# A change to a kernel

A Trainium2 kernel in Tile for eight cores. Each change is traced through the code before it is run; then its result is given, and at the end why.

## The inputs

From the reference program:

~~~python
kernel_name = 'mk_xattn_ffn_d2_seqx_r4_ba8db4'
~~~

The reference program's inputs, by name, type and shape, before any split over the cores:

~~~text
x: bfloat16 [4, 512, 512]
ctx_2048: bfloat16 [4, 512, 512]
mask_Bx1xS2_ff0: bfloat16 [4, 1, 512]
L0_ffn_Wsh_up: bfloat16 [2, 512, 256]
L0_ffn_Wsh_down: bfloat16 [2, 256, 512]
L0_ffn_Wrt_up: bfloat16 [16, 512, 256]
L0_ffn_Wrt_down: bfloat16 [16, 256, 512]
L0_ffn_W_router: bfloat16 [512, 16]
L1_xattn_Wq: bfloat16 [512, 2048]
L1_xattn_Wk: bfloat16 [512, 2048]
L1_xattn_Wv: bfloat16 [512, 2048]
L1_xattn_Wo: bfloat16 [2048, 512]
L1_ffn_W1: bfloat16 [2048, 512]
L1_ffn_W2: bfloat16 [512, 2048]
L1_ffn_W3: bfloat16 [2048, 512]
~~~

## The kernel

This version passes the check below.

~~~python
import functools
import numpy as np
import ml_dtypes
from concourse import bass, mybir
from concourse.libnrt import (
    TRN2_NUM_CORES_PER_NODE,
    PhysicalAddress,
    get_dma_mask_from_physical,
    logical_to_physical_core_id,
)
from concourse.kernels.custom_comms.operand import DstId, remote_transfer
F32 = mybir.dt.float32
I32 = mybir.dt.int32
BF = mybir.dt.bfloat16
AX = mybir.AxisListType
AL = mybir.AluOpType
AF = mybir.ActivationFunctionType
GROUPS = [list(range(8))]
NODE = TRN2_NUM_CORES_PER_NODE
PAIR_SPEC = ("core_a", "core_b")
ALL_SPEC = ("core_a", "core_b", "hbm")
def input_shard_spec():
    return {
        "x": (PAIR_SPEC, "hbm", None),
        "ctx_2048": (PAIR_SPEC, None, None),
        "mask_Bx1xS2_ff0": (PAIR_SPEC, None, None),
        "L1_xattn_Wk": (None, "hbm"),
        "L1_xattn_Wv": (None, "hbm"),
        "L1_ffn_W1": (ALL_SPEC, None),
        "L1_ffn_W2": (ALL_SPEC, None),
        "L1_ffn_W3": (ALL_SPEC, None),
    }
def _hadamard(n):
    h = np.array([[1.0]], dtype=np.float32)
    while h.shape[0] < n:
        h = np.block([[h, h], [h, -h]])
    return h
@functools.cache
def _same_arms():
    return [logical_to_physical_core_id(g, 0, trn_type="TRN2") for g in range(NODE)] == [
        logical_to_physical_core_id(g, 1, trn_type="TRN2") for g in range(NODE)
    ]
def _arm_target(arm, rank):
    lg = arm.logical % NODE
    tgt = lg - lg % 8 + rank
    phys = logical_to_physical_core_id(tgt, arm.node_id_4 & 1, trn_type="TRN2")
    mask = get_dma_mask_from_physical(arm.pa.phys, phys)
    pa = PhysicalAddress.from_phys(phys)
    return DstId(rid=pa.rid, pnc=pa.pnc), [e for e in range(16) if mask >> e & 1]
def kernel(tc, ins, outs):
    nc = tc.nc
    out = outs[0]
    n_arms = NODE if _same_arms() else 4 * NODE
    ident_d = nc.inline_tensor(np.eye(128, dtype=np.float32).astype(ml_dtypes.bfloat16), name="ident_b")
    had_d = nc.inline_tensor(_hadamard(128).astype(ml_dtypes.bfloat16), name="had128")
    sel = np.zeros((16, 16, 128), np.float32)
    for e in range(16):
        sel[e, e, :] = 1.0
    sel_d = nc.inline_tensor(sel.astype(ml_dtypes.bfloat16), name="sel16")
    from contextlib import ExitStack
    with ExitStack() as st:
        C = st.enter_context(tc.sbuf_pool(name="const", bufs=1))
        wk2 = st.enter_context(tc.sbuf_pool(name="work", bufs=2))
        wk4 = st.enter_context(tc.sbuf_pool(name="work4", bufs=4))
        OV = st.enter_context(tc.sbuf_pool(name="ov", bufs=1))
        turns = {}
        def ov(name, shape, dtype, off):
            return OV.tile(shape, dtype, name=name, tag="%s_%d" % (name, off), offset=off)
        def rot(name, shape, dtype, off, n, size):
            k = turns.get(name, 0)
            turns[name] = k + 1
            return OV.tile(shape, dtype, name=name, tag="%s_%d" % (name, k), offset=off + (k % n) * size)
        KB = 1024
        pmm = st.enter_context(tc.psum_pool(name="pmm", bufs=4))
        ptr = st.enter_context(tc.psum_pool(name="ptr", bufs=2))
        pac = st.enter_context(tc.psum_pool(name="pac", bufs=2))
        ET = mybir.EngineType
        st.enter_context(tc.manual_schedule(engines={ET.PE, ET.Pool, ET.SP}))
        early = ExitStack()
        early.enter_context(tc.manual_schedule(engines={ET.PE, ET.Pool, ET.SP, ET.Activation, ET.DVE}))
        x_bf = ov("x_bf", [128, 2, 512], BF, 90 * KB)
        nc.sync.dma_start(out=x_bf[:], in_=ins["x"][0].rearrange("(t p) f -> p t f", p=128))
        identb = C.tile([128, 128], BF, name="identb")
        nc.scalar.dma_start(out=identb[:], in_=ident_d[:])
        ctx = ov("ctx", [128, 4, 512], BF, 48 * KB)
        nc.sync.dma_start(out=ctx[:], in_=ins["ctx_2048"][0].rearrange("(t p) f -> p t f", p=128))
        wk_src = ins["L1_xattn_Wk"][:].rearrange("(c p) f -> p c f", p=128)
        wv_src = ins["L1_xattn_Wv"][:].rearrange("(c p) f -> p c f", p=128)
        Wk = [C.tile([128, 4, 512], BF, name="Wk%d" % i, tag="wkv%d" % i) for i in range(2)]
        Wv = [C.tile([128, 4, 512], BF, name="Wv%d" % i, tag="wkv%d" % (2 + i)) for i in range(2)]
        nc.sync.dma_start(out=Wk[0][:], in_=wk_src[:, :, 0:512])
        nc.sync.dma_start(out=Wk[1][:], in_=wk_src[:, :, 512:1024])
        nc.sync.dma_start(out=Wv[0][:], in_=wv_src[:, :, 0:512])
        nc.sync.dma_start(out=Wv[1][:], in_=wv_src[:, :, 512:1024])
        pid = nc.sync.partition_id()
        hb = nc.sync.snap(pid % 2)
        warm = C.tile([128, 512], BF, name="warm")
        nc.vector.memset(warm[:], 0.0)
        nhalf = C.tile([128, 1], F32, name="nhalf")
        nc.gpsimd.memset(nhalf[:], -0.5)
        ones2 = C.tile([2, 128], F32, name="ones2")
        nc.gpsimd.memset(ones2[:], 1.0)
        amall = C.tile([2, 8, 1], F32, name="amall")
        Kown = C.tile([128, 8, 512], BF, name="Kown")
        Vown = C.tile([128, 4, 1024], BF, name="Vown")
        Kpeer = C.tile([128, 8, 512], BF, name="Kpeer")
        Vpeer = C.tile([128, 4, 1024], BF, name="Vpeer")
        ccA = tc.collective(replica_groups=GROUPS, shared_outs=[amall[:], Kpeer[:], Vpeer[:]], sems=2)
        cc = ccA.__enter__()
        bias_b = ov("bias_b", [128, 512], BF, 114 * KB)
        nc.scalar.dma_start(out=bias_b[:], in_=ins["mask_Bx1xS2_ff0"][0, 0].partition_broadcast(128))
        def ln_a(xt):
            s6 = wk4.tile([128, 6], F32, name="s6")
            nc.vector.bn_stats(out=s6[:], in_=xt)
            mv = wk4.tile([128, 2], F32, name="mv")
            nc.vector.bn_aggr(out=mv[:], in_=s6[:])
            rs = wk4.tile([128, 1], F32, name="rs")
            ve = wk4.tile([128, 1], F32, name="ve")
            nc.vector.tensor_scalar(out=ve[:], in0=mv[:, 1:2], scalar1=1e-5, scalar2=None, op0=AL.add)
            nc.gpsimd.tensor_tensor(out=rs[:], in0=ve[:], in1=nhalf[:], op=AL.pow)
            return mv, rs
        def normed(xt, mr, dst):
            nc.vector.tensor_scalar(
                out=dst, in0=xt, scalar1=mr[0][:, 0:1], scalar2=mr[1][:], op0=AL.subtract, op1=AL.mult
            )
        def ln_pre(xt):
            mr = ln_a(xt)
            xn = wk2.tile([128, 512], BF, name="xn")
            normed(xt, mr, xn[:])
            return xn
        def transpose4(src, dst):
            pt = ptr.tile([128, 4, 128], BF, name="pt")
            for c in range(4):
                nc.tensor.transpose(pt[:, c, :], src[:, c * 128 : (c + 1) * 128], identb[:])
            nc.vector.tensor_copy(out=dst, in_=pt[:])
        def ln_post(xn, nm):
            xT = C.tile([128, 4, 128], BF, name="xT" + nm)
            transpose4(xn, xT[:])
            return xT
        pw_ = pac.tile([128, 512], F32, name="acc")
        for i in range(9):
            nc.tensor.matmul(pw_[:], lhsT=warm[:, 0:128], rhs=warm[:], start=True, stop=True)
        identf = C.tile([128, 128], F32, name="identf")
        nc.vector.tensor_copy(out=identf[:], in_=identb[:])
        y = ov("y", [128, 2, 512], F32, 60 * KB)
        am = C.tile([128, 2], F32, name="am")
        s6 = [wk4.tile([128, 6], F32, name="s6") for _ in range(2)]
        st_ = [
            (wk4.tile([128, 2], F32, name="mv"), wk4.tile([128, 1], F32, name="rs")) for _ in range(2)
        ]
        ve = [wk4.tile([128, 1], F32, name="ve") for _ in range(2)]
        for t in range(2):
            nc.vector.bn_stats(out=s6[t][:], in_=x_bf[:, t, :])
        for t in range(2):
            nc.vector.bn_aggr(out=st_[t][0][:], in_=s6[t][:])
        for t in range(2):
            nc.vector.tensor_scalar(out=ve[t][:], in0=st_[t][0][:, 1:2], scalar1=1e-5, scalar2=None, op0=AL.add)
            nc.gpsimd.tensor_tensor(out=st_[t][1][:], in0=ve[t][:], in1=nhalf[:], op=AL.pow)
        nc.vector.tensor_reduce(
            out=am[:, 1:2], in_=ctx[:], axis=AX.XY, op=AL.max, apply_absolute_value=True
        )
        for t in range(2):
            normed(x_bf[:, t, :], st_[t], y[:, t, :])
        nc.vector.tensor_reduce(out=am[:, 0:1], in_=y[:], axis=AX.XY, op=AL.max, apply_absolute_value=True)
        ctxT = ov("ctxT", [128, 4, 512], BF, 68 * KB)
        for c in range(4):
            pt = ptr.tile([128, 4, 128], BF, name="pt")
            for kt in range(4):
                nc.tensor.transpose(pt[:, kt, :], ctx[:, kt, c * 128 : (c + 1) * 128], identb[:])
            nc.scalar.copy(ctxT[:, c, :], pt[:].rearrange("p a b -> p (a b)"))
        def k_head(h):
            p = pmm.tile([128, 512], F32, name="mm")
            for c in range(4):
                nc.tensor.matmul(
                    p[:], lhsT=Wk[h // 4][:, c, (h % 4) * 128 : (h % 4 + 1) * 128], rhs=ctxT[:, c, :],
                    start=c == 0, stop=c == 3,
                )
            nc.scalar.copy(Kown[:, h, :], p[:])
        def v_part(i):
            hf, kt = i // 4, i % 4
            p = pmm.tile([128, 512], F32, name="mm")
            for c in range(4):
                nc.tensor.matmul(
                    p[:], lhsT=ctxT[:, c, kt * 128 : (kt + 1) * 128], rhs=Wv[hf][:, c, :],
                    start=c == 0, stop=c == 3,
                )
            nc.scalar.copy(Vown[:, kt, hf * 512 : (hf + 1) * 512], p[:])
        for h in range(3):
            k_head(h)
        pam = pac.tile([2, 128], F32, name="acc")
        nc.tensor.matmul(pam[:], lhsT=am[:], rhs=identf[:], start=True, stop=True)
        amloc = C.tile([2, 1], F32, name="amloc")
        nc.vector.tensor_reduce(out=amloc[:], in_=pam[:], axis=AX.X, op=AL.max)
        inc = cc.remote_dma_broadcast_einops(
            amall[:], amloc[:], remote_sem=cc.sems[0], repeat="R p f -> S p R f"
        )
        cc.wait_inc(cc.sems[0], inc, acquire=[amall[:]])
        xb = ov("xb", [128, 2, 512], F32, 64 * KB)
        for t in range(2):
            nc.gpsimd.tensor_tensor(out=xb[:, t, :], in0=x_bf[:, t, :], in1=bias_b[:], op=AL.add)
        k_head(3)
        gm = C.tile([2, 1], F32, name="gm")
        nc.vector.tensor_reduce(out=gm[:], in_=amall[:].rearrange("p a b -> p (a b)"), axis=AX.X, op=AL.max)
        gd = C.tile([2, 2], F32, name="gd")
        nc.vector.tensor_scalar(out=gd[:], in0=identf[0:2, 0:2], scalar1=gm[:, 0:1], scalar2=None, op0=AL.mult)
        pg = pac.tile([128, 2], F32, name="acc")
        nc.tensor.matmul(pg[:], lhsT=ones2[:], rhs=gd[:], start=True, stop=True)
        gb = C.tile([128, 2], F32, name="gb")
        nc.vector.tensor_scalar(out=gb[:], in0=pg[:], scalar1=1e-12, scalar2=None, op0=AL.max)
        rg = C.tile([128, 2], F32, name="rg")
        nc.vector.reciprocal(rg[:], gb[:])
        VK = float(2 ** 20 + 1)
        sv = C.tile([128, 2], F32, name="sv")
        nc.vector.tensor_scalar(out=sv[:], in0=rg[:], scalar1=448.0, scalar2=None, op0=AL.mult)
        inv = C.tile([128, 1], F32, name="inv")
        nc.vector.tensor_scalar(
            out=inv[:], in0=gb[:, 0:1], scalar1=gb[:, 1:2], scalar2=1.0 / (448.0 * 448.0), op0=AL.mult, op1=AL.mult
        )
        gate = ov("gate", [2, 18, 1024], BF, 0)
        nc.vector.tensor_copy(out=gate[:, :, 0], in_=amall[:, 0:1, 0].to_broadcast([2, 18]))
        wup, wdn = [], []
        def load_expert(i):
            u = rot("wu", [128, 4, 256], BF, 0, 8, 2 * KB)
            d = rot("wd", [128, 2, 512], BF, 16 * KB, 10, 2 * KB)
            srcu = ins["L0_ffn_Wsh_up"][i] if i < 2 else ins["L0_ffn_Wrt_up"][i - 2]
            srcd = ins["L0_ffn_Wsh_down"][i] if i < 2 else ins["L0_ffn_Wrt_down"][i - 2]
            nc.sync.dma_start(out=u[:], in_=srcu.rearrange("(c p) f -> p c f", p=128))
            nc.sync.dma_start(out=d[:], in_=srcd.rearrange("(c p) f -> p c f", p=128))
            wup.append(u)
            wdn.append(d)
        load_expert(0)
        Wr = C.tile([128, 4, 16], BF, name="Wr")
        nc.sync.dma_start(out=Wr[:], in_=ins["L0_ffn_W_router"][:].rearrange("(c p) f -> p c f", p=128))
        W13 = ov("W13", [128, 2, 2, 512], BF, 52 * KB)
        nc.sync.dma_start(out=W13[:, 0], in_=ins["L1_ffn_W1"][:].rearrange("(t p) f -> p t f", p=128))
        load_expert(1)
        nc.sync.dma_start(out=W13[:, 1], in_=ins["L1_ffn_W3"][:].rearrange("(t p) f -> p t f", p=128))
        W2 = ov("W2", [64, 2048], BF, 56 * KB)
        nc.sync.dma_start(out=W2[:], in_=ins["L1_ffn_W2"][:])
        had = C.tile([128, 128], BF, name="had")
        nc.sync.dma_start(out=had[:], in_=had_d[:])
        selt = C.tile([16, 16, 128], BF, name="selt")
        nc.sync.dma_start(out=selt[:], in_=sel_d[:])
        for i in range(2, 8):
            load_expert(i)
        Wq = C.tile([128, 2, 4, 1024], BF, name="Wq")
        wq_src = ins["L1_xattn_Wq"][:].rearrange("(c p) f -> p c f", p=128)
        for s, off in ((0, hb * 1024), (1, (1 - hb) * 1024)):
            nc.sync.dma_start(out=Wq[:, s], in_=wq_src[:, :, bass.ds(off, 1024)])
        ctxq = ov("ctxq", [128, 4, 512], BF, 72 * KB)
        xq = ov("xq", [128, 2, 512], BF, 92 * KB)
        M0 = float(1.5 * 2 ** 14)
        def q_scale(src, k):
            z = rot("qz", [128, 512], F32, 98 * KB, 3, 2 * KB)
            nc.scalar.activation(z[:], src, AF.Copy, scale=sv[:, k : k + 1])
            return z
        def q_pool(z):
            t1 = rot("qt", [128, 512], F32, 110 * KB, 2, 2 * KB)
            nc.scalar.mul(t1[:], z[:], VK)
            d = rot("qd", [128, 512], F32, 104 * KB, 3, 2 * KB)
            nc.gpsimd.tensor_tensor(out=d[:], in0=t1[:], in1=z[:], op=AL.subtract)
            nc.gpsimd.tensor_tensor(out=d[:], in0=t1[:], in1=d[:], op=AL.subtract)
            return d
        def q_dve(z):
            d = rot("qd", [128, 512], F32, 104 * KB, 3, 2 * KB)
            nc.vector.scalar_tensor_tensor(
                out=d[:], in0=z[:], scalar=VK, in1=z[:], op0=AL.mult, op1=AL.subtract
            )
            nc.vector.scalar_tensor_tensor(
                out=d[:], in0=z[:], scalar=VK, in1=d[:], op0=AL.mult, op1=AL.subtract
            )
            return d
        def q_fin(d, dst):
            nc.vector.tensor_scalar(out=dst, in0=d[:], scalar1=M0, scalar2=M0, op0=AL.add, op1=AL.subtract)
            nc.vector.tensor_scalar(out=dst, in0=dst, scalar1=448.0, scalar2=-448.0, op0=AL.min, op1=AL.max)
        xqT = ov("xqT", [128, 2, 4, 128], BF, 94 * KB)
        def q_round(z):
            return [
                lambda d: nc.vector.scalar_tensor_tensor(
                    out=d[:], in0=z[:], scalar=VK, in1=z[:], op0=AL.mult, op1=AL.subtract
                ),
                lambda d: nc.vector.scalar_tensor_tensor(
                    out=d[:], in0=z[:], scalar=VK, in1=d[:], op0=AL.mult, op1=AL.subtract
                ),
            ]
        def q_dve2(z0, z1, dst0, dst1):
            d = [rot("qd", [128, 512], F32, 104 * KB, 3, 2 * KB) for _ in range(2)]
            for k in range(2):
                for z_, d_ in ((z0, d[0]), (z1, d[1])):
                    q_round(z_)[k](d_)
            for d_, o in ((d[0], dst0), (d[1], dst1)):
                nc.vector.tensor_scalar(out=o, in0=d_[:], scalar1=M0, scalar2=M0, op0=AL.add, op1=AL.subtract)
            for o in (dst0, dst1):
                nc.vector.tensor_scalar(out=o, in0=o, scalar1=448.0, scalar2=-448.0, op0=AL.min, op1=AL.max)
        z3 = q_scale(ctx[:, 3, :], 1)
        zx = q_scale(y[:, 0, :], 0)
        d3 = q_pool(z3)
        k_head(4)
        z0 = q_scale(ctx[:, 0, :], 1)
        q_dve2(zx, z0, xq[:, 0, :], ctxq[:, 0, :])
        k_head(5)
        d2 = q_pool(q_scale(ctx[:, 2, :], 1))
        k_head(6)
        z1 = q_scale(ctx[:, 1, :], 1)
        k_head(7)
        v_part(0)
        v_part(1)
        q_fin(d3, ctxq[:, 3, :])
        transpose4(xq[:, 0, :], xqT[:, 0])
        zy = q_scale(y[:, 1, :], 0)
        q_dve2(z1, zy, ctxq[:, 1, :], xq[:, 1, :])
        v_part(2)
        v_part(3)
        q_fin(d2, ctxq[:, 2, :])
        v_part(4)
        x1 = C.tile([128, 2, 512], F32, name="x1")
        def l0_mm(t):
            p = pac.tile([128, 512], F32, name="acc")
            for n, c in enumerate((0, 3, 1, 2)):
                nc.tensor.matmul(p[:], lhsT=xqT[:, t, c, :], rhs=ctxq[:, c, :], start=n == 0, stop=n == 3)
            nc.vector.scalar_tensor_tensor(
                out=x1[:, t, :], in0=p[:], scalar=inv[:, 0:1], in1=xb[:, t, :], op0=AL.mult, op1=AL.add
            )
        xn0 = [None, None]
        l0_mm(0)
        mr = ln_a(x1[:, 0, :])
        transpose4(xq[:, 1, :], xqT[:, 1])
        xn0[0] = wk2.tile([128, 512], BF, name="xn")
        normed(x1[:, 0, :], mr, xn0[0][:])
        v_part(5)
        l0_mm(1)
        xn0[1] = ln_pre(x1[:, 1, :])
        v_part(6)
        v_part(7)
        for arm in tc.SwitchCoreId([mybir.EngineType.Pool], n=n_arms):
            dst, eng = _arm_target(arm, (arm.logical % 8) ^ 1)
            eng = eng[: len(eng) // 2 * 2]
            half = len(eng) // 2
            kv_inc = 2 * half
            tr = []
            for es, s_, d_ in ((eng[:half], Kown, Kpeer), (eng[half:], Vown, Vpeer)):
                tr.append(
                    remote_transfer(
                        dst_ids=[dst], dma_engine_mask=sum(1 << e for e in es),
                        remote_sem=cc.sems[1].sem,
                        src=s_[:].rearrange("p a b -> p (a b)"), dst=d_[:].rearrange("p a b -> p (a b)"),
                    )
                )
            cc.remote_dma_fused(tr)
        cc.wait_inc(cc.sems[1], kv_inc, acquire=[Kpeer[:], Vpeer[:]])
        ccA.__exit__(None, None, None)
        wsend = ov("wsend", [128, 3, 1024], BF, 84 * KB)
        def w13_T(w):
            pt = ptr.tile([128, 4, 2, 128], BF, name="pt")
            for c in range(4):
                for hh in range(2):
                    nc.tensor.transpose(pt[:, c, hh, :], W13[:, w, hh, c * 128 : (c + 1) * 128], identb[:])
            nc.scalar.copy(wsend[:, w, :], pt[:].rearrange("p a b c -> p (a b c)"))
        w2t = ov("w2t", [128, 1024], BF, 96 * KB)
        def w2_T():
            pt = ptr.tile([128, 16, 64], BF, name="pt")
            for a in range(16):
                nc.tensor.transpose(pt[:, a, :], W2[:, a * 128 : (a + 1) * 128], identb[0:64, 0:64])
            nc.scalar.copy(w2t[:], pt[:].rearrange("p a b -> p (a b)"))
        gT = C.tile([16, 256], BF, name="gT")
        gates = {}
        def router(t):
            pl = ptr.tile([128, 16], F32, name="pt")
            for c in range(4):
                nc.tensor.matmul(pl[:], lhsT=xT0[t][:, c, :], rhs=Wr[:, c, :], start=c == 0, stop=c == 3)
            lg = wk2.tile([128, 16], F32, name="lg")
            nc.vector.tensor_copy(out=lg[:], in_=pl[:])
            m8 = wk2.tile([128, 8], F32, name="m8")
            nc.vector.max(out=m8[:], in_=lg[:])
            nm = wk2.tile([128, 1], F32, name="nm")
            nc.vector.tensor_scalar(out=nm[:], in0=m8[:, 0:1], scalar1=-1.0, scalar2=None, op0=AL.mult)
            ex = wk2.tile([128, 16], F32, name="ex")
            sm = wk2.tile([128, 1], F32, name="sm")
            nc.scalar.activation(ex[:], lg[:], AF.Exp, bias=nm[:, 0:1], accum_out=sm[:])
            rsm = wk2.tile([128, 1], F32, name="rsm")
            nc.vector.reciprocal(rsm[:], sm[:])
            g1 = wk2.tile([128, 16], F32, name="g1")
            nc.vector.scalar_tensor_tensor(
                out=g1[:], in0=lg[:], scalar=m8[:, 1:2], in1=ex[:], op0=AL.is_ge, op1=AL.mult
            )
            g2 = wk2.tile([128, 16], BF, name="g2")
            nc.vector.tensor_scalar(out=g2[:], in0=g1[:], scalar1=rsm[:, 0:1], scalar2=None, op0=AL.mult)
            gates[t] = g2
        def gate_T(t):
            pgt = ptr.tile([16, 128], BF, name="pt")
            nc.tensor.transpose(pgt[:], gates[t][:], identb[:])
            nc.vector.tensor_copy(out=gT[:, t * 128 : (t + 1) * 128], in_=pgt[:])
        gbc = ov("gbc", [128, 16, 256], BF, 98 * KB)
        yacc = [pac.tile([128, 512], F32, name="acc") for _ in range(2)]
        mids, ups = {}, {}
        def up_part(i, t):
            if t == 0:
                ups[i] = pmm.tile([128, 2, 256], F32, name="mm")
            p = ups[i]
            for j in range(2):
                for c in range(4):
                    nc.tensor.matmul(
                        p[:, j, t * 128 : (t + 1) * 128], lhsT=wup[i][:, c, j * 128 : (j + 1) * 128],
                        rhs=xT0[t][:, c, :], start=c == 0, stop=c == 3,
                    )
            if t == 1 and i > 2:
                up_act(i)
        def up_act(i):
            if True:
                p = ups[i]
                m = rot("mid", [128, 2, 256], BF, 36 * KB, 6, KB)
                nc.scalar.activation(m[:], p[:], AF.Gelu)
                mids[i] = m
        def gate_bc(e):
            pgb = ptr.tile([128, 2, 256], F32, name="pt")
            for q in range(2):
                nc.tensor.matmul(pgb[:, q, :], lhsT=selt[:, e + q, :], rhs=gT[:], start=True, stop=True)
            nc.scalar.copy(gbc[:, e : e + 2, :], pgb[:])
        def gate_mul(i):
            mg = rot("midg", [128, 2, 256], BF, 64 * KB, 12, KB)
            for j in range(2):
                nc.vector.tensor_tensor(out=mg[:, j, :], in0=mids[i][:, j, :], in1=gbc[:, i - 2, :], op=AL.mult)
            mids[i] = mg
        def moe_down(i, t):
            for j in range(2):
                nc.tensor.matmul(
                    yacc[t][:], lhsT=mids[i][:, j, t * 128 : (t + 1) * 128], rhs=wdn[i][:, j, :],
                    start=(i == 0 and j == 0), stop=(i == 17 and j == 1),
                )
        LAG, HOLD = 3, 8
        xT0 = [ln_post(xn0[0], "b0"), None]
        router(0)
        up_part(0, 0)
        up_part(1, 0)
        up_part(2, 0)
        xT0[1] = ln_post(xn0[1], "b1")
        router(1)
        up_part(0, 1)
        up_part(1, 1)
        up_part(2, 1)
        for i in range(3):
            up_act(i)
        early.close()
        fw = [ov("fw%d" % i, [128, 16, 64], F32, (76 + 4 * i) * KB) for i in range(2)]
        def fwht_w2():
            for hf in range(2):
                p = ptr.tile([128, 512], F32, name="pt")
                nc.tensor.matmul(p[:], lhsT=had[:], rhs=w2t[:, hf * 512 : (hf + 1) * 512], start=True, stop=True)
                nc.scalar.mul(
                    fw[0][:, hf * 8 : (hf + 1) * 8, :].rearrange("p a b -> p (a b)"), p[:],
                    float(1.0 / np.sqrt(2048.0)),
                )
            cur = 0
            for s in range(4):
                h = 1 << s
                src = fw[cur][:].rearrange("p (g two h) d -> p g two (h d)", two=2, h=h)
                if s < 3:
                    dst = fw[1 - cur][:].rearrange("p (g two h) d -> p g two (h d)", two=2, h=h)
                else:
                    dst = wsend[:, 2, :].rearrange("p (g two hd) -> p g two hd", two=2, hd=h * 64)
                nc.gpsimd.tensor_tensor(out=dst[:, :, 0, :], in0=src[:, :, 0, :], in1=src[:, :, 1, :], op=AL.add)
                nc.gpsimd.tensor_tensor(
                    out=dst[:, :, 1, :], in0=src[:, :, 0, :], in1=src[:, :, 1, :], op=AL.subtract
                )
                cur = 1 - cur
        CUTS = ((0, 4), (4, 6), (6, 8))
        fin = [C.tile([128, 8, 256], BF, name="fin%d" % i, tag="wkv%d" % i) for i in range(3)]
        fin34 = C.tile([128, 2, 8, 128], BF, name="fin34", tag="wkv3")
        fin = [f[:] for f in fin] + [fin34[:, 0], fin34[:, 1]]
        junk = C.tile([128, 2], F32, name="junk")
        Wo = ov("Wo", [128, 2, 8, 512], BF, 48 * KB)
        wo_src = ins["L1_xattn_Wo"][:]
        for i in range(2, 18 + LAG):
            if i < 18:
                if i == 3:
                    gate_T(0)
                    gate_T(1)
                if i % 2 == 1:
                    gate_bc(i - 3)
                if i > 2:
                    up_part(i, 0)
                    up_part(i, 1)
                if i == 17:
                    nc.scalar.activation(junk[:, 0:1], mids[17][:, 0, 0:1], AF.Exp)
            if i == 3:
                w2_T()
            if i == 4:
                fwht_w2()
            if i in (6, 7):
                w13_T(i - 6)
            if 3 <= i <= 18:
                gate_mul(i - 1)
            if i >= LAG:
                moe_down(i - LAG, 0)
                if i - LAG < HOLD:
                    moe_down(i - LAG, 1)
            if i >= LAG and i - LAG + 8 < 18:
                load_expert(i - LAG + 8)
            if i == 12:
                for s, off in ((0, hb * 1024), (1, (1 - hb) * 1024)):
                    nc.sync.dma_start(
                        out=Wo[:, s], in_=wo_src[bass.ds(off, 1024), :].rearrange("(c p) f -> p c f", p=128)
                    )
        x2 = C.tile([128, 2, 512], F32, name="x2")
        nc.vector.tensor_tensor(out=x2[:, 0, :], in0=yacc[0][:], in1=x1[:, 0, :], op=AL.add)
        xn1 = [ln_pre(x2[:, 0, :])]
        for i in range(HOLD, HOLD + 6):
            moe_down(i, 1)
        xT1 = [ln_post(xn1[0], "c0"), None]
        for i in range(HOLD + 6, 18):
            moe_down(i, 1)
        nc.vector.tensor_tensor(out=x2[:, 1, :], in0=yacc[1][:], in1=x1[:, 1, :], op=AL.add)
        xn1.append(ln_pre(x2[:, 1, :]))
        wall = ov("wall", [128, 8, 3, 1024], BF, 0 * KB)
        ccB = tc.collective(
            replica_groups=GROUPS, shared_outs=[wall[:]] + fin, sems=5
        )
        cc = ccB.__enter__()
        inc = cc.remote_dma_broadcast_einops(
            wall[:].rearrange("p r w f -> p r (w f)"), wsend[:].rearrange("p w f -> p (w f)"),
            remote_sem=cc.sems[0], repeat="R p f -> S p R f",
        )
        cc.wait_inc(cc.sems[0], inc, acquire=[wall[:]])
        x3 = ov("x3", [128, 2, 512], F32, 88 * KB)
        qT = ov("qT", [128, 2, 16, 128], BF, 64 * KB)
        oT = ov("oT", [128, 2, 16, 128], BF, 72 * KB)
        SC = float(1.0 / np.sqrt(128.0))
        qp = {}
        def q_head(t, h):
            if h % 4 == 0:
                qp[t] = pmm.tile([128, 4, 128], F32, name="mm")
            p = qp[t]
            for c in range(4):
                nc.tensor.matmul(
                    p[:, h % 4, :], lhsT=Wq[:, h // 8, c, (h % 8) * 128 : (h % 8 + 1) * 128],
                    rhs=xT1[t][:, c, :], start=c == 0, stop=c == 3,
                )
            if h % 4 == 3:
                nc.scalar.mul(qT[:, t, h - 3 : h + 1, :], p[:], SC)
        pns, pTs, pos = {}, {}, {}
        def scores(t, h):
            Kt = (Kown if h < 8 else Kpeer)[:, h % 8, :]
            p = pmm.tile([128, 512], F32, name="mm")
            nc.tensor.matmul(p[:], lhsT=qT[:, t, h, :], rhs=Kt, start=True, stop=True)
            nmx = wk4.tile([128, 1], F32, name="nmx")
            nc.vector.tensor_reduce(out=nmx[:], in_=p[:], axis=AX.X, op=AL.max, negate=True)
            pe = rot("pe", [128, 512], BF, 94 * KB, 4, KB)
            ssum = wk4.tile([128, 1], F32, name="ssum")
            nc.scalar.activation(pe[:], p[:], AF.Exp, bias=nmx[:, 0:1], accum_out=ssum[:])
            rsu = wk4.tile([128, 1], F32, name="rsu")
            nc.vector.reciprocal(rsu[:], ssum[:])
            pn = rot("pn", [128, 512], BF, 98 * KB, 6, KB)
            nc.gpsimd.tensor_scalar(
                out=pn[:], in0=pe[:], scalar1=rsu[:, 0:1], scalar2=1.0, op0=AL.mult, op1=AL.mult
            )
            pns[t, h] = pn
        def probs_T(t, j):
            ptt = ptr.tile([128, 2, 4, 128], BF, name="pt")
            for k in range(2):
                for c in range(4):
                    nc.tensor.transpose(ptt[:, k, c, :], pns[t, 2 * j + k][:, c * 128 : (c + 1) * 128], identb[:])
            pT = rot("pT", [128, 2, 4, 128], BF, 104 * KB, 3, 2 * KB)
            nc.vector.tensor_copy(out=pT[:], in_=ptt[:])
            pTs[t, j] = pT
        def av(t, j):
            if j % 2 == 0:
                pos[t] = pac.tile([128, 4, 128], F32, name="acc")
            po = pos[t]
            for k in range(2):
                h = 2 * j + k
                Vt = Vown if h < 8 else Vpeer
                for c in range(4):
                    nc.tensor.matmul(
                        po[:, h % 4, :], lhsT=Vt[:, c, (h % 8) * 128 : (h % 8 + 1) * 128],
                        rhs=pTs[t, j][:, k, c, :], start=c == 0, stop=c == 3,
                    )
            if j % 2 == 1:
                g = j // 2
                nc.scalar.copy(oT[:, t, g * 4 : (g + 1) * 4, :], po[:])
        pw = {}
        def wo(t, hs):
            for h in hs:
                if h == 0:
                    pw[t] = pmm.tile([128, 512], F32, name="mm")
                nc.tensor.matmul(
                    pw[t][:], lhsT=oT[:, t, h, :], rhs=Wo[:, h // 8, h % 8, :], start=h == 0, stop=h == 15
                )
        def attn_out(t):
            nc.vector.tensor_tensor(out=x3[:, t, :], in0=pw[t][:], in1=x2[:, t, :], op=AL.add)
            return ln_pre(x3[:, t, :])
        steps = [(t, j) for t in range(2) for j in range(8)]
        fill = {i: [] for i in range(16)}
        q1 = list(range(16))
        for i, n in zip(range(2, 11), (2, 2, 2, 2, 2, 2, 2, 1, 1)):
            for _ in range(n):
                fill[i].append(functools.partial(q_head, 1, q1.pop(0)))
        for i, hs in ((11, (0, 3)), (12, (3, 6)), (13, (6, 9)), (14, (9, 12)), (15, (12, 16))):
            fill[i].append(functools.partial(wo, 0, range(*hs)))
        xn2 = [None, None]
        def score_pair(i):
            t, j = steps[i]
            scores(t, 2 * j)
            scores(t, 2 * j + 1)
        for g in range(4):
            for h in range(4 * g, 4 * g + 4):
                q_head(0, h)
            if 1 <= g < 3:
                score_pair(g - 1)
        xT1[1] = ln_post(xn1[1], "c1")
        for i in range(2, 16 + 2):
            if i < 16:
                score_pair(i)
                for f in fill[i]:
                    f()
                if i == 15:
                    xn2[0] = attn_out(0)
            probs_T(*steps[i - 2])
            if i >= 3:
                av(*steps[i - 3])
        nc.scalar.activation(junk[:, 1:2], pns[1, 15][:, 0:1], AF.Silu)
        wo(1, range(0, 12))
        av(*steps[15])
        xT2 = [ln_post(xn2[0], "d0"), None]
        fin_src = ov("fin_src", [128, 2, 512], BF, 92 * KB)
        hid = [ov("hid%d" % t, [128, 16, 128], BF, (80 + 4 * t) * KB) for t in range(2)]
        def ffn_up(t, g):
            pg_ = pmm.tile([128, 4, 128], F32, name="mm")
            pl_ = pmm.tile([128, 4, 128], F32, name="mm")
            for w, p in ((0, pg_), (1, pl_)):
                for k in range(4):
                    hc = g * 4 + k
                    for c in range(4):
                        lo = c * 256 + (hc % 2) * 128
                        nc.tensor.matmul(
                            p[:, k, :], lhsT=wall[:, hc // 2, w, lo : lo + 128], rhs=xT2[t][:, c, :],
                            start=c == 0, stop=c == 3,
                        )
            sg = rot("sg", [128, 4, 128], BF, 110 * KB, 4, KB)
            nc.scalar.activation(sg[:], pg_[:], AF.Silu)
            nc.vector.tensor_tensor(out=hid[t][:, g * 4 : (g + 1) * 4, :], in0=sg[:], in1=pl_[:], op=AL.mult)
        def ffn_down(t, r0, nr, ks, pd):
            for a in ks:
                nc.tensor.matmul(
                    pd[:].rearrange("p (r d) -> p r d", r=nr), lhsT=hid[t][:, a, :],
                    rhs=wall[:, r0 : r0 + nr, 2, a * 64 : (a + 1) * 64], start=a == 0, stop=a == 15,
                )
        dsts = out[:].rearrange("b (s t p) f -> t p (b s) f", t=2, p=128)
        def send(t, lo, n, dst_tiles, sem):
            k = len(dst_tiles)
            w = n // k
            def engines(src, dst_phys):
                m = get_dma_mask_from_physical(src, dst_phys)
                es = [e for e in range(16) if m >> e & 1]
                return es[: min(len(es), 8) // k * k]
            for arm in tc.SwitchCoreId([mybir.EngineType.Pool, mybir.EngineType.SP], n=n_arms):
                r = arm.logical % 8
                lg_ = arm.logical % NODE
                phys = [
                    logical_to_physical_core_id(lg_ - lg_ % 8 + q, arm.node_id_4 & 1, trn_type="TRN2")
                    for q in range(8)
                ]
                if r:
                    pa = PhysicalAddress.from_phys(phys[0])
                    es = engines(arm.pa.phys, phys[0])
                    per = len(es) // k
                    cc.remote_dma_fused(
                        [
                            remote_transfer(
                                dst_ids=[DstId(rid=pa.rid, pnc=pa.pnc)],
                                dma_engine_mask=sum(1 << e for e in es[q * per : (q + 1) * per]),
                                remote_sem=sem.sem, src=fin_src[:, t, lo + q * w : lo + (q + 1) * w],
                                dst=f[:, r, 0:w],
                            )
                            for q, f in enumerate(dst_tiles)
                        ]
                    )
                else:
                    nc.sync.dma_start(
                        out=dsts[t][:, 0, lo : lo + n], in_=fin_src[:, t, lo : lo + n]
                    )
                    total = sum(len(engines(phys[q], phys[0])) for q in range(1, 8))
                    cc.wait_inc(sem, total, acquire=list(dst_tiles))
                    for q, f in enumerate(dst_tiles):
                        nc.sync.dma_start(
                            out=dsts[t][:, 1:8, lo + q * w : lo + (q + 1) * w], in_=f[:, 1:8, 0:w]
                        )
        ffn_up(0, 0)
        wo(1, range(12, 16))
        xn2[1] = attn_out(1)
        ffn_up(0, 1)
        ffn_up(0, 2)
        xT2[1] = ln_post(xn2[1], "d1")
        ffn_up(0, 3)
        ffn_up(1, 0)
        pd = pac.tile([128, 512], F32, name="acc")
        ffn_down(0, 0, 8, range(16), pd)
        nc.vector.tensor_tensor(out=fin_src[:, 0, :], in0=pd[:], in1=x3[:, 0, :], op=AL.add)
        send(0, 0, 512, fin[0:2], cc.sems[1])
        for g in range(1, 4):
            ffn_up(1, g)
        for q, (r0, r1) in enumerate(CUTS):
            pd = pac.tile([128, (r1 - r0) * 64], F32, name="acc")
            ffn_down(1, r0, r1 - r0, range(16), pd)
            sl = slice(r0 * 64, r1 * 64)
            nc.vector.tensor_tensor(out=fin_src[:, 1, sl], in0=pd[:], in1=x3[:, 1, sl], op=AL.add)
            send(1, r0 * 64, (r1 - r0) * 64, fin[2 + q : 3 + q], cc.sems[2 + q])
        ccB.__exit__(None, None, None)
~~~

## The check

Each version is built for the chip and then run in the instruction-level simulator with its race detector on. The run must end, and the outputs must be finite and agree with the reference within bounds. A version can fail by a data race, a semaphore race, a deadlock, NaN or inf, wrong values, a read of memory that it has not written, or a refusal by the build. The simulator fills memory that was never written with NaN and refuses most reads of bytes that still belong to an earlier tile. Tile gives a tile its slot at its first write; tiles of one tag take their slots in the order in which the code first writes them, while other ready work may be reordered; a deadlock over slots is found when the kernel is built. The race detector takes semaphore waits and drains, with what follows from them, as order. Queue order serves between TensorE's matmuls and transposes, except in the row-tile case below; on another engine it does not order a compute instruction's write after an earlier compute instruction's read, whatever the distance. It also counts as data races, when nothing orders them, two engines on one PSUM bank and 32-partition quadrant, reads included; two matmuls from different row tiles of one tiling mode into one bank and quadrant; and two Pool instructions in which different Q7 cores both read or both write the same 16 partitions, the cores being counted from each operand's start partition. A wait on an engine's compute instruction covers its earlier compute instructions. Most reads of SBUF or PSUM bytes last written under another tensor's name are refused, padding included.

## Change 1, to the kernel above

~~~diff
--- before.py
+++ after.py
@@ -251,104 +251,83 @@
         xq = ov("xq", [128, 2, 512], BF, 92 * KB)
         M0 = float(1.5 * 2 ** 14)
         def q_scale(src, k):
-            z = rot("qz", [128, 512], F32, 98 * KB, 3, 2 * KB)
+            z = rot("qz", [128, 512], F32, 98 * KB, 6, 2 * KB)
             nc.scalar.activation(z[:], src, AF.Copy, scale=sv[:, k : k + 1])
             return z
         def q_pool(z):
             t1 = rot("qt", [128, 512], F32, 110 * KB, 2, 2 * KB)
             nc.scalar.mul(t1[:], z[:], VK)
-            d = rot("qd", [128, 512], F32, 104 * KB, 3, 2 * KB)
+            d = rot("qd", [128, 512], F32, 76 * KB, 6, 2 * KB)
             nc.gpsimd.tensor_tensor(out=d[:], in0=t1[:], in1=z[:], op=AL.subtract)
             nc.gpsimd.tensor_tensor(out=d[:], in0=t1[:], in1=d[:], op=AL.subtract)
             return d
-        def q_dve(z):
-            d = rot("qd", [128, 512], F32, 104 * KB, 3, 2 * KB)
+        def q_a(z):
+            d = rot("qd", [128, 512], F32, 76 * KB, 6, 2 * KB)
             nc.vector.scalar_tensor_tensor(
                 out=d[:], in0=z[:], scalar=VK, in1=z[:], op0=AL.mult, op1=AL.subtract
             )
+            return d
+        def q_b(z, d):
             nc.vector.scalar_tensor_tensor(
                 out=d[:], in0=z[:], scalar=VK, in1=d[:], op0=AL.mult, op1=AL.subtract
             )
-            return d
-        def q_fin(d, dst):
+        def q_c(d, dst):
             nc.vector.tensor_scalar(out=dst, in0=d[:], scalar1=M0, scalar2=M0, op0=AL.add, op1=AL.subtract)
+        def q_d(dst):
             nc.vector.tensor_scalar(out=dst, in0=dst, scalar1=448.0, scalar2=-448.0, op0=AL.min, op1=AL.max)
         xqT = ov("xqT", [128, 2, 4, 128], BF, 94 * KB)
-        def q_round(z):
-            return [
-                lambda d: nc.vector.scalar_tensor_tensor(
-                    out=d[:], in0=z[:], scalar=VK, in1=z[:], op0=AL.mult, op1=AL.subtract
-                ),
-                lambda d: nc.vector.scalar_tensor_tensor(
-                    out=d[:], in0=z[:], scalar=VK, in1=d[:], op0=AL.mult, op1=AL.subtract
-                ),
-            ]
-        def q_dve2(z0, z1, dst0, dst1):
-            d = [rot("qd", [128, 512], F32, 104 * KB, 3, 2 * KB) for _ in range(2)]
-            for k in range(2):
-                for z_, d_ in ((z0, d[0]), (z1, d[1])):
-                    q_round(z_)[k](d_)
-            for d_, o in ((d[0], dst0), (d[1], dst1)):
-                nc.vector.tensor_scalar(out=o, in0=d_[:], scalar1=M0, scalar2=M0, op0=AL.add, op1=AL.subtract)
-            for o in (dst0, dst1):
-                nc.vector.tensor_scalar(out=o, in0=o, scalar1=448.0, scalar2=-448.0, op0=AL.min, op1=AL.max)
-        z3 = q_scale(ctx[:, 3, :], 1)
-        zx = q_scale(y[:, 0, :], 0)
-        d3 = q_pool(z3)
-        k_head(4)
-        z0 = q_scale(ctx[:, 0, :], 1)
-        q_dve2(zx, z0, xq[:, 0, :], ctxq[:, 0, :])
-        k_head(5)
-        d2 = q_pool(q_scale(ctx[:, 2, :], 1))
-        k_head(6)
-        z1 = q_scale(ctx[:, 1, :], 1)
-        k_head(7)
-        v_part(0)
-        v_part(1)
-        q_fin(d3, ctxq[:, 3, :])
-        transpose4(xq[:, 0, :], xqT[:, 0])
-        zy = q_scale(y[:, 1, :], 0)
-        q_dve2(z1, zy, ctxq[:, 1, :], xq[:, 1, :])
-        v_part(2)
-        v_part(3)
-        q_fin(d2, ctxq[:, 2, :])
-        v_part(4)
         x1 = C.tile([128, 2, 512], F32, name="x1")
         def l0_mm(t):
             p = pac.tile([128, 512], F32, name="acc")
-            for n, c in enumerate((0, 3, 1, 2)):
+            for n, c in enumerate((0, 3, 2, 1)):
                 nc.tensor.matmul(p[:], lhsT=xqT[:, t, c, :], rhs=ctxq[:, c, :], start=n == 0, stop=n == 3)
             nc.vector.scalar_tensor_tensor(
                 out=x1[:, t, :], in0=p[:], scalar=inv[:, 0:1], in1=xb[:, t, :], op0=AL.mult, op1=AL.add
             )
-        xn0 = [None, None]
+        zx = q_scale(y[:, 0, :], 0)
+        dx = q_a(zx)
+        z3 = q_scale(ctx[:, 3, :], 1)
+        d3 = q_pool(z3)
+        q_b(zx, dx)
+        z0 = q_scale(ctx[:, 0, :], 1)
+        k_head(4)
+        q_c(dx, xq[:, 0, :])
+        d0 = q_a(z0)
+        q_d(xq[:, 0, :])
+        q_b(z0, d0)
+        z2 = q_scale(ctx[:, 2, :], 1)
+        d2 = q_pool(z2)
+        k_head(5)
+        z1 = q_scale(ctx[:, 1, :], 1)
+        k_head(6)
+        transpose4(xq[:, 0, :], xqT[:, 0])
+        q_c(d0, ctxq[:, 0, :])
+        d1 = q_a(z1)
+        q_d(ctxq[:, 0, :])
+        q_c(d3, ctxq[:, 3, :])
+        q_b(z1, d1)
+        zy = q_scale(y[:, 1, :], 0)
+        dy = q_pool(zy)
+        k_head(7)
+        v_part(0)
+        q_d(ctxq[:, 3, :])
+        q_c(d1, ctxq[:, 1, :])
+        q_c(d2, ctxq[:, 2, :])
+        q_d(ctxq[:, 1, :])
+        q_d(ctxq[:, 2, :])
+        v_part(1)
+        v_part(2)
+        v_part(3)
         l0_mm(0)
-        mr = ln_a(x1[:, 0, :])
+        q_c(dy, xq[:, 1, :])
+        v_part(4)
+        q_d(xq[:, 1, :])
         transpose4(xq[:, 1, :], xqT[:, 1])
-        xn0[0] = wk2.tile([128, 512], BF, name="xn")
-        normed(x1[:, 0, :], mr, xn0[0][:])
+        xn0 = [ln_pre(x1[:, 0, :]), None]
         v_part(5)
         l0_mm(1)
+        xT0 = [ln_post(xn0[0], "b0"), None]
         xn0[1] = ln_pre(x1[:, 1, :])
-        v_part(6)
-        v_part(7)
-        for arm in tc.SwitchCoreId([mybir.EngineType.Pool], n=n_arms):
-            dst, eng = _arm_target(arm, (arm.logical % 8) ^ 1)
-            eng = eng[: len(eng) // 2 * 2]
-            half = len(eng) // 2
-            kv_inc = 2 * half
-            tr = []
-            for es, s_, d_ in ((eng[:half], Kown, Kpeer), (eng[half:], Vown, Vpeer)):
-                tr.append(
-                    remote_transfer(
-                        dst_ids=[dst], dma_engine_mask=sum(1 << e for e in es),
-                        remote_sem=cc.sems[1].sem,
-                        src=s_[:].rearrange("p a b -> p (a b)"), dst=d_[:].rearrange("p a b -> p (a b)"),
-                    )
-                )
-            cc.remote_dma_fused(tr)
-        cc.wait_inc(cc.sems[1], kv_inc, acquire=[Kpeer[:], Vpeer[:]])
-        ccA.__exit__(None, None, None)
         wsend = ov("wsend", [128, 3, 1024], BF, 84 * KB)
         def w13_T(w):
             pt = ptr.tile([128, 4, 2, 128], BF, name="pt")
@@ -427,11 +406,12 @@
                     yacc[t][:], lhsT=mids[i][:, j, t * 128 : (t + 1) * 128], rhs=wdn[i][:, j, :],
                     start=(i == 0 and j == 0), stop=(i == 17 and j == 1),
                 )
-        LAG, HOLD = 3, 8
-        xT0 = [ln_post(xn0[0], "b0"), None]
+        LAG, HOLD = 4, 8
+        v_part(6)
         router(0)
         up_part(0, 0)
         up_part(1, 0)
+        v_part(7)
         up_part(2, 0)
         xT0[1] = ln_post(xn0[1], "b1")
         router(1)
@@ -440,6 +420,23 @@
         up_part(2, 1)
         for i in range(3):
             up_act(i)
+        for arm in tc.SwitchCoreId([mybir.EngineType.Pool], n=n_arms):
+            dst, eng = _arm_target(arm, (arm.logical % 8) ^ 1)
+            eng = eng[: len(eng) // 2 * 2]
+            half = len(eng) // 2
+            kv_inc = 2 * half
+            tr = []
+            for es, s_, d_ in ((eng[:half], Kown, Kpeer), (eng[half:], Vown, Vpeer)):
+                tr.append(
+                    remote_transfer(
+                        dst_ids=[dst], dma_engine_mask=sum(1 << e for e in es),
+                        remote_sem=cc.sems[1].sem,
+                        src=s_[:].rearrange("p a b -> p (a b)"), dst=d_[:].rearrange("p a b -> p (a b)"),
+                    )
+                )
+            cc.remote_dma_fused(tr)
+        cc.wait_inc(cc.sems[1], kv_inc, acquire=[Kpeer[:], Vpeer[:]])
+        ccA.__exit__(None, None, None)
         early.close()
         fw = [ov("fw%d" % i, [128, 16, 64], F32, (76 + 4 * i) * KB) for i in range(2)]
         def fwht_w2():
@@ -463,33 +460,31 @@
                     out=dst[:, :, 1, :], in0=src[:, :, 0, :], in1=src[:, :, 1, :], op=AL.subtract
                 )
                 cur = 1 - cur
-        CUTS = ((0, 4), (4, 6), (6, 8))
-        fin = [C.tile([128, 8, 256], BF, name="fin%d" % i, tag="wkv%d" % i) for i in range(3)]
-        fin34 = C.tile([128, 2, 8, 128], BF, name="fin34", tag="wkv3")
-        fin = [f[:] for f in fin] + [fin34[:, 0], fin34[:, 1]]
+        CUTS = ((0, 4), (4, 8))
+        fin = [C.tile([128, 8, 256], BF, name="fin%d" % i, tag="wkv%d" % i)[:] for i in range(4)]
         junk = C.tile([128, 2], F32, name="junk")
         Wo = ov("Wo", [128, 2, 8, 512], BF, 48 * KB)
         wo_src = ins["L1_xattn_Wo"][:]
         for i in range(2, 18 + LAG):
             if i < 18:
-                if i == 3:
-                    gate_T(0)
-                    gate_T(1)
-                if i % 2 == 1:
-                    gate_bc(i - 3)
                 if i > 2:
                     up_part(i, 0)
                     up_part(i, 1)
                 if i == 17:
                     nc.scalar.activation(junk[:, 0:1], mids[17][:, 0, 0:1], AF.Exp)
             if i == 3:
+                gate_T(0)
+                gate_T(1)
+            if i == 4:
                 w2_T()
-            if i == 4:
+            if i == 5:
                 fwht_w2()
-            if i in (6, 7):
-                w13_T(i - 6)
-            if 3 <= i <= 18:
-                gate_mul(i - 1)
+            if i in (8, 10):
+                w13_T(i // 2 - 4)
+            if i >= 4 and i % 2 == 0 and i < 20:
+                gate_bc(i - 4)
+            if 4 <= i <= 19:
+                gate_mul(i - 2)
             if i >= LAG:
                 moe_down(i - LAG, 0)
                 if i - LAG < HOLD:
@@ -507,20 +502,6 @@
         for i in range(HOLD, HOLD + 6):
             moe_down(i, 1)
         xT1 = [ln_post(xn1[0], "c0"), None]
-        for i in range(HOLD + 6, 18):
-            moe_down(i, 1)
-        nc.vector.tensor_tensor(out=x2[:, 1, :], in0=yacc[1][:], in1=x1[:, 1, :], op=AL.add)
-        xn1.append(ln_pre(x2[:, 1, :]))
-        wall = ov("wall", [128, 8, 3, 1024], BF, 0 * KB)
-        ccB = tc.collective(
-            replica_groups=GROUPS, shared_outs=[wall[:]] + fin, sems=5
-        )
-        cc = ccB.__enter__()
-        inc = cc.remote_dma_broadcast_einops(
-            wall[:].rearrange("p r w f -> p r (w f)"), wsend[:].rearrange("p w f -> p (w f)"),
-            remote_sem=cc.sems[0], repeat="R p f -> S p R f",
-        )
-        cc.wait_inc(cc.sems[0], inc, acquire=[wall[:]])
         x3 = ov("x3", [128, 2, 512], F32, 88 * KB)
         qT = ov("qT", [128, 2, 16, 128], BF, 64 * KB)
         oT = ov("oT", [128, 2, 16, 128], BF, 72 * KB)
@@ -591,23 +572,44 @@
         steps = [(t, j) for t in range(2) for j in range(8)]
         fill = {i: [] for i in range(16)}
         q1 = list(range(16))
-        for i, n in zip(range(2, 11), (2, 2, 2, 2, 2, 2, 2, 1, 1)):
+        for i, n in zip(range(4, 12), (2, 2, 2, 2, 2, 2, 2, 2)):
             for _ in range(n):
                 fill[i].append(functools.partial(q_head, 1, q1.pop(0)))
-        for i, hs in ((11, (0, 3)), (12, (3, 6)), (13, (6, 9)), (14, (9, 12)), (15, (12, 16))):
+        for i, hs in ((12, (0, 4)), (13, (4, 8)), (14, (8, 12)), (15, (12, 16))):
             fill[i].append(functools.partial(wo, 0, range(*hs)))
         xn2 = [None, None]
         def score_pair(i):
             t, j = steps[i]
             scores(t, 2 * j)
             scores(t, 2 * j + 1)
-        for g in range(4):
+        def q_group(g):
             for h in range(4 * g, 4 * g + 4):
                 q_head(0, h)
-            if 1 <= g < 3:
-                score_pair(g - 1)
-        xT1[1] = ln_post(xn1[1], "c1")
+        moe_down(14, 1)
+        q_group(0)
+        q_group(1)
+        moe_down(15, 1)
+        score_pair(0)
+        q_group(2)
+        moe_down(16, 1)
+        score_pair(1)
+        moe_down(17, 1)
+        nc.vector.tensor_tensor(out=x2[:, 1, :], in0=yacc[1][:], in1=x1[:, 1, :], op=AL.add)
+        xn1.append(ln_pre(x2[:, 1, :]))
+        q_group(3)
+        wall = ov("wall", [128, 8, 3, 1024], BF, 0 * KB)
+        ccB = tc.collective(
+            replica_groups=GROUPS, shared_outs=[wall[:]] + fin, sems=4
+        )
+        cc = ccB.__enter__()
+        inc = cc.remote_dma_broadcast_einops(
+            wall[:].rearrange("p r w f -> p r (w f)"), wsend[:].rearrange("p w f -> p (w f)"),
+            remote_sem=cc.sems[0], repeat="R p f -> S p R f",
+        )
+        cc.wait_inc(cc.sems[0], inc, acquire=[wall[:]])
         for i in range(2, 16 + 2):
+            if i == 4:
+                xT1[1] = ln_post(xn1[1], "c1")
             if i < 16:
                 score_pair(i)
                 for f in fill[i]:
~~~

### Trace

1. The hunks, in order.
 - `qz` rotates over 6 slots (98–110 KB), and `qd` moves to 76 KB with 6 slots (76–88 KB).
 - `q_dve2` is split into `q_a`..`q_d`, the quantise phase is reordered, and `l0_mm` sums in chunk order 0,3,2,1.
 - The K/V exchange (`cc.sems[1]`, `Kpeer`, `Vpeer`) moves after the first three `up_act`. `v_part(6)` and `v_part(7)` move into the router phase.
 - `LAG` becomes 4, and `gate_T`, `gate_bc`, `gate_mul`, `w2_T`, `fwht_w2` and `w13_T` shift in the expert loop.
 - `CUTS` becomes two cuts, `fin` four tiles on `wkv0..3`, and `ccB` has 4 semaphores.
 - `moe_down(14..17, 1)` now interleaves with `q_group` and `score_pair`. `ccB` and the weight broadcast come after them, `ln_post(.., "c1")` runs at i=4, and q-head fills run over steps 4–11.

2. Quantise buffers. The `qz` order is zx, z3, z0, z2, z1, zy, at 98, 100, 102, 104, 106 and 108 KB, ending at 110 KB where `qt` begins. The `qd` order is dx, d3, d0, d2, d1, dy, at 76 through 86 KB, ending at 88 KB. `ctxq` ends at 76 KB and `x_bf` starts at 90 KB, so no live input is overlapped. `fw` (76–84) and `wsend` (84–90) come later, after the last `q_c`. Nothing wrong here.

3. Could the early fixed order on ACT, DVE, Pool and PE form a cycle? `qt` has 2 slots: the third `q_pool` (zy) reuses slot 0, waiting on Pool's d3 work, which needs only z3 and its t1. DVE's `q_c(d3, ...)` needs that same Pool work. PE's first `transpose4` needs `q_d(xq[:, 0, :])`, issued earlier on DVE. `l0_mm(0)` needs all four `ctxq` chunks; their `q_d` calls all precede it. `q_d` on chunk 3 follows its `q_c`. Each wait points backwards, so no cycle.

4. Values: `q_a`, `q_b`, `q_c`, `q_d` are the same four operations as before, with the same scalars. `xq[:, 1, :]` now goes through `q_pool`, whose t1−(t1−z) is the same split. The destinations all match. The sum order changes only rounding.

5. PSUM around the router: `mm` has 4 slots. The first writes run v6, ups0, ups1, v7, ups2. The last takes v6's slot, which is freed by ACT's `Vown` copy, issued before. `acc` has 2: the second `l0_mm` result is freed by its DVE read before `yacc` is first written. Both fit.

6. K/V exchange: all eight `v_part` and `k_head` calls now precede the send, so `Kown` and `Vown` are written. `kv_inc` and its wait move together with the acquire. `fin` on `wkv0..3` follows the last `Wk`/`Wv` reads.

7. Expert loop, i = 2..21.
 - At i=3 `gate_T` runs.
 - At i=4 `gate_bc(0)` writes `gbc` 0–1 and `gate_mul(2)` reads gbc 0. At i=5 `gate_mul(3)` reads gbc 1.
 - At i=6 `moe_down(2, 0)` follows `gate_mul(2)`.
 - At i=18 `gate_bc(14)` comes before `gate_mul(16)`, and at i=19 `gate_mul(17)` reads gbc 15. At i=21 `moe_down(17, 0)` runs.
 - `mid`: `mids[i]` reuses the slot of i−6, consumed at iteration i−4.
 - Weights: expert 8 loads at i=4 and is used at i=8; expert 17 loads at i=13 and is used at i=17. The `wd` slots for 10..17 reuse 0..7, whose t=1 uses are not held (`HOLD` = 8).
 - `w13_T(i // 2 - 4)` gives 0 and 1 at i=8 and 10, before the `Wo` load at i=12 that overlaps W13.
 All of these agree.

8. `midg` placement: `rot("midg", ..., 64 * KB, 12, KB)`, turn k = i−2. Experts 2..13 take slots 0..11. Then 14 takes slot 0 (64–65 KB), 15 slot 1 (65–66), 16 slot 2 (66–67) and 17 slot 3 (67–68). Their old holders are experts 2..5, whose both halves were used in the loop. The t=1 halves of 8..17 are still read after the loop.

9. What now writes 64–72 KB, and when? `qT = ov("qT", [128, 2, 16, 128], BF, 64 * KB)` is 8 KB per partition: t=0 at 64–68 KB, t=1 at 68–72 KB. The first write is `nc.scalar.mul(qT[:, t, h - 3 : h + 1, :], p[:], SC)` at h=3 of `q_group(0)`. In the old text every `moe_down(.., 1)` preceded `q_head`. The new order is `moe_down(14, 1)`, `q_group(0)`, `q_group(1)`, `moe_down(15, 1)`, `score_pair(0)`, `q_group(2)`, `moe_down(16, 1)`, `score_pair(1)`, `moe_down(17, 1)`.

10. So are mids[15], [16] and [17] still live when `qT` is first written? Yes: `moe_down(15, 1)` reads 65–66 KB, `moe_down(16, 1)` 66–67 and `moe_down(17, 1)` 67–68, all inside `qT`. A tile takes its slot at its first write, so `qT` must wait for the release of every tile on its bytes, and mids[17] is released by `moe_down(17, 1)`.

11. Can PE reach that matmul? PE is under `manual_schedule`, so its order is as written. `score_pair(0)` issues `nc.tensor.matmul(p[:], lhsT=qT[:, t, h, :], ...)`, needing the ACT write of `qT`. That write waits for `moe_down(17, 1)`, which stands behind `score_pair(0)` on PE. ACT being free after `early.close()` does not help: no ACT order makes PE pass its own queue. The cycle is closed: PE scores → ACT `qT` → release of mids[17] → PE.

12. `q_group(1)` writes heads 4–7 at 65–66 KB, exactly mids[15], while `moe_down(15, 1)` follows it in the text. `qT` waits for that release too, but `moe_down(15, 1)` stands before `score_pair(0)` on PE, so this pair alone closes no cycle.

13. Remaining places: `fill` puts 16 q-heads of t=1 over steps 4–11, before step 8 reads qT of t=1 only in part: step 8 needs heads 0–1, and 8 were done by step 7. `sems=4` covers indices 0..3, with the cuts using 2 and 3. `fin[2]` and `fin[3]` are 256 wide, matching the cuts. Both hold.

14. Forecast: the one fault is the `qT` placement over live `midg` slots. It holds on every schedule because PE's order is fixed, and it should be met as a slot deadlock when the kernel is built. The secondary possibility is a refused read of mids[15].

Verdict before the run: it deadlocks (chance of passing: 5 in 100).

### Result

The version deadlocked.

~~~text
concourse.bass_interp.DeadlockException: Deadlock detected!
Tile qT_1663 (needed by I-1684, InstActivation from kernel.py::520) is waiting for a slot of tag 'qT_65536' of pool 'ov' (bufs=1); live tiles on the bytes of that tag's free slots: midg_1617, midg_1622.
If tiles on the same bytes must be live at the same time, give one of them other bytes, for example with offset= or a larger ring window.
Core 0, ins I-1706, InstMatmult from kernel.py::525 deadlocked waiting for instruction I-1684, InstActivation from kernel.py::520 to complete in instruction I-1706
Core 0, ins I-1708, InstTensorReduce from kernel.py::527 deadlocked waiting for instruction I-1706, InstMatmult from kernel.py::525 to complete in instruction I-1708
Core 0, ins I-1711, InstActivation from kernel.py::530 deadlocked waiting for instruction I-1708, InstTensorReduce from kernel.py::527 to complete in instruction I-1711
Core 0, ins I-1713, InstReciprocal from kernel.py::532 deadlocked waiting for instruction I-1711, InstActivation from kernel.py::530 to complete in instruction I-1713
Core 0, ins I-1715, InstTensorScalarPtr from kernel.py::534 deadlocked waiting for instruction I-1711, InstActivation from kernel.py::530 to complete in instruction I-1715
Core 0, ins I-1715, InstTensorScalarPtr from kernel.py::534 deadlocked waiting for instruction I-1713, InstReciprocal from kernel.py::532 to complete in instruction I-1715
Core 0, ins I-1717, InstMatmult from kernel.py::525 deadlocked waiting for instruction I-1684, InstActivation from kernel.py::520 to complete in instruction I-1717
Core 0, ins I-1717, InstMatmult from kernel.py::525 deadlocked waiting for instruction I-1706, InstMatmult from kernel.py::525 to start in instruction I-1717
Core 0, ins I-1719, InstTensorReduce from kernel.py::527 deadlocked waiting for instruction I-1717, InstMatmult from kernel.py::525 to complete in instruction I-1719
Core 0, ins I-1719, InstTensorReduce from kernel.py:
~~~

## Trying a fix

Steps 10 and 11 found this. qT_1663 is `qT`, I-1684 its ACT write and I-1706 the first score matmul; midg_1617 and midg_1622 are likely experts 16 and 17. Starting the `midg` ring eight turns later puts experts 14 to 17 at 72–76 KB, outside `qT`.

~~~diff
--- before.py
+++ after.py
@@ -64,5 +64,5 @@
         wk4 = st.enter_context(tc.sbuf_pool(name="work4", bufs=4))
         OV = st.enter_context(tc.sbuf_pool(name="ov", bufs=1))
-        turns = {}
+        turns = {"midg": 8}
         def ov(name, shape, dtype, off):
             return OV.tile(shape, dtype, name=name, tag="%s_%d" % (name, off), offset=off)
~~~

Experts 6 to 13 now hold 64–72 KB last, and their final reads precede `q_group(0)` on PE, so `qT` can be written before the scores. `oT` meets experts 14 to 17 at 72–76 KB, but its first write follows `moe_down(17, 1)`. The ring keeps 12 slots and its span; `ctxq` is finished before the first gated tile. The races and values of the reordered phases are untested so far, which is the larger risk. Chance of passing: 80 in 100.

The patched version passed the check.

The run confirms that the shifted `midg` ring removes the cycle; it was checked in the simulator, not on a chip. The patch cures the fault for the check and gives up no part of the change. `oT` now shares bytes with experts 14 to 17, but its first write already followed `moe_down(17, 1)`. Moving `score_pair(0)` and `score_pair(1)` behind `moe_down(17, 1)` would also break the cycle, at the cost of that interleaving. The pass covers the reordered phases together; no hunk was tested alone.

## Why change 1 failed

The deciding rule is Tile's placement rule: of tiles placed by offset that overlap, the first writes keep program order, and each waits for the last use of the tiles written earlier on its bytes. Here the printed message shows it. Before the change, the same `midg` line was safe because every `moe_down(.., 1)` call came before the first `q_head`, so no last use stood behind a reader of `qT`.

On a chip. The build stops while the instructions are being ordered, so no program exists and nothing reaches a chip.

The trace in hindsight. The verdict and the fault named in the forecast were right. Steps 8 to 11 decide it, and they hold. Step 10's three live tiles (15, 16, 17) are those still unread in program order at `qT`'s first write; the message lists two, which fits `moe_down(15, 1)` standing before `score_pair(0)`.

One sentence of step 7 is false for two experts: `mids[6]` and `mids[7]` reuse the slots of the shared experts 0 and 1, which no `gate_mul` reads and which `moe_down` consumes at iterations 4 and 5, that is i−2 and not i−4. The reuse is still in order, so the step's conclusion on `mid` stands.

The patched version keeps the reordered quantise phase, exchange, expert loop and fills, so its pass supports the conclusions of steps 2 to 7 and 13 in the simulator. The refused read of mids[15], offered in step 14 as a secondary outcome, did not appear; the patched version puts that tile at 73–74 KB.

To carry over. When consumers of one tile are interleaved later on a manually ordered engine, list the offset-placed tiles first written in between, and check that none covers bytes whose last reader stands behind a reader of the new tile.
